# Final-tiles tail: part of the last hidden-layer gating and low-part splitting moved from the Vector engine to ScalarE copies and GpSimd

A Trainium2 kernel in raw Bass, reviewed for correctness before it was run.

## The reference

~~~python
import numpy as np
import jax
import jax.numpy as jnp
def _softmax(x, axis=-1):
    return jax.nn.softmax(x, axis=axis)
def _gelu(x):
    return jax.nn.gelu(x, approximate=True)
def _silu(x):
    return jax.nn.silu(x)
def _sigmoid(x):
    return jax.nn.sigmoid(x)
def _layernorm(x, axis=-1, eps=1e-05):
    m = jnp.mean(x, axis=axis, keepdims=True)
    v = jnp.var(x, axis=axis, keepdims=True)
    return (x - m) / jnp.sqrt(v + eps)
def _scatter_add(tgt, idx, src, axis=0):
    return tgt.at[idx].add(src)
def _segment_sum(src, seg, n):
    return jax.ops.segment_sum(src, seg, n)
kernel_name = 'mk_xattn_ffn_d1_seqx_r4_f7fc60'
def setup_inputs(seed: int=0):
    np.random.seed(seed)
    _w = jnp.asarray
    def _rec_inputs():
        import jax
        import jax.numpy as jnp
        _rk = jax.random.key(seed)
        x = -0.0003929 + 0.9999 * jax.random.normal(jax.random.fold_in(_rk, 1), (4, 1024, 256), jnp.float32)
        _lenS = 1024 - jax.random.randint(jax.random.fold_in(_rk, 7), (4,), 0, max(1, 1024 // 4) + 1, jnp.int32)
        _lenS2 = 154 - jax.random.randint(jax.random.fold_in(_rk, 8), (4,), 0, max(1, 154 // 4) + 1, jnp.int32)
        _ctx_768P = jax.random.normal(jax.random.fold_in(_rk, 11), (4, 16, 192), jnp.float32)
        _ctx_768c = jax.random.dirichlet(jax.random.fold_in(_rk, 511), 0.3 * jnp.ones((16,), jnp.float32), (4, 154))
        _ctx_768t = jnp.einsum('bsk,bkd->bsd', _ctx_768c, _ctx_768P)
        _ctx_768t = _ctx_768t * jax.lax.rsqrt(jnp.mean(jnp.square(_ctx_768t)) + 1e-12) * 0.953939
        ctx_768 = -0.00055796 + 0.999787 * (_ctx_768t + 0.3 * jax.random.normal(jax.random.fold_in(_rk, 611), (4, 154, 192), jnp.float32))
        return (x, ctx_768)
    x, ctx_768 = _rec_inputs()
    def _L0_xattn_setup():
        import jax, jax.numpy as jnp
        import numpy as np
        HEADS = 16
        DIM_HEAD = 64
        SCALE = DIM_HEAD ** (-0.5)
        key = jax.random.key(seed)
        ks = jax.random.split(key, 6)
        B, N, C = (4, 1024, 256)
        M, Cc = (128, 192)
        inner = HEADS * DIM_HEAD
        s = lambda d: d ** (-0.5)
        return {'x': jax.random.normal(ks[0], (B, N, C), jnp.float32), 'context': jax.random.normal(ks[1], (B, M, Cc), jnp.float32), 'Wq': jax.random.normal(ks[2], (C, inner), jnp.float32) * s(C), 'Wk': jax.random.normal(ks[3], (Cc, inner), jnp.float32) * s(Cc), 'Wv': jax.random.normal(ks[4], (Cc, inner), jnp.float32) * s(Cc), 'Wo': jax.random.normal(ks[5], (inner, C), jnp.float32) * s(inner), 'bo': jnp.zeros((C,), jnp.float32)}
    _L0_xattn_all = _L0_xattn_setup()
    _L0_xattn_in = {k: v for k, v in _L0_xattn_all.items() if k in ('Wq', 'Wk', 'Wv', 'Wo', 'bo')}
    del _L0_xattn_all
    def _L0_ffn_setup():
        import jax, jax.numpy as jnp
        import numpy as np
        BLOCK = 16
        _GRID = jnp.array([0.0, 0.5, 1.0, 1.5, 2.0, 3.0, 4.0, 6.0], dtype=jnp.float32)
        _MID = jnp.array([0.25, 0.75, 1.25, 1.75, 2.5, 3.5, 5.0], dtype=jnp.float32)
        def fp4_quant_dequant(x):
            shape = x.shape
            xb = x.reshape(shape[:-1] + (shape[-1] // BLOCK, BLOCK))
            scale = jnp.max(jnp.abs(xb), axis=-1, keepdims=True) / 6.0
            scale = jnp.maximum(scale, jnp.float32(1e-12))
            xn = xb / scale
            idx = jnp.searchsorted(_MID, jnp.abs(xn))
            q = _GRID[idx] * jnp.sign(xn) * scale
            return q.reshape(shape)
        def fp4_linear(x, w):
            xq = fp4_quant_dequant(x)
            wq = fp4_quant_dequant(w)
            return jnp.einsum('bsk,nk->bsn', xq, wq)
        key = jax.random.key(seed)
        k1, k2, k3, k4 = jax.random.split(key, 4)
        H, I = (256, 704)
        x = jax.random.normal(k1, (4, 1024, H), dtype=jnp.float32)
        w_gate = jax.random.normal(k2, (I, H), dtype=jnp.float32) * 0.02
        w_up = jax.random.normal(k3, (I, H), dtype=jnp.float32) * 0.02
        w_down = jax.random.normal(k4, (H, I), dtype=jnp.float32) * 0.02
        return {'x': x, 'w_gate': w_gate, 'w_up': w_up, 'w_down': w_down}
    _L0_ffn_all = _L0_ffn_setup()
    _L0_ffn_in = {k: v for k, v in _L0_ffn_all.items() if k in ('w_gate', 'w_up', 'w_down')}
    del _L0_ffn_all
    return {'x': x, 'ctx_768': ctx_768, 'L0_xattn_Wq': _L0_xattn_in['Wq'], 'L0_xattn_Wk': _L0_xattn_in['Wk'], 'L0_xattn_Wv': _L0_xattn_in['Wv'], 'L0_xattn_Wo': _L0_xattn_in['Wo'], 'L0_xattn_bo': _L0_xattn_in['bo'], 'L0_ffn_w_gate': _L0_ffn_in['w_gate'], 'L0_ffn_w_up': _L0_ffn_in['w_up'], 'L0_ffn_w_down': _L0_ffn_in['w_down']}
def reference(x, ctx_768, L0_xattn_Wq, L0_xattn_Wk, L0_xattn_Wv, L0_xattn_Wo, L0_xattn_bo, L0_ffn_w_gate, L0_ffn_w_up, L0_ffn_w_down):
    import jax
    import jax.numpy as jnp
    def _L0_xattn_ref(x, context, Wq, Wk, Wv, Wo, bo):
        import jax, jax.numpy as jnp
        import numpy as np
        HEADS = 16
        DIM_HEAD = 64
        SCALE = DIM_HEAD ** (-0.5)
        B, N, _ = x.shape
        M = context.shape[1]
        q = (x @ Wq).reshape(B, N, HEADS, DIM_HEAD).transpose(0, 2, 1, 3)
        k = (context @ Wk).reshape(B, M, HEADS, DIM_HEAD).transpose(0, 2, 1, 3)
        v = (context @ Wv).reshape(B, M, HEADS, DIM_HEAD).transpose(0, 2, 1, 3)
        dots = jnp.einsum('bhnd,bhmd->bhnm', q, k) * SCALE
        attn = jax.nn.softmax(dots, axis=-1)
        out = jnp.einsum('bhnm,bhmd->bhnd', attn, v)
        out = out.transpose(0, 2, 1, 3).reshape(B, N, HEADS * DIM_HEAD)
        return out @ Wo + bo
    def _L0_ffn_ref(x, w_gate, w_up, w_down):
        import jax, jax.numpy as jnp
        import numpy as np
        BLOCK = 16
        _GRID = jnp.array([0.0, 0.5, 1.0, 1.5, 2.0, 3.0, 4.0, 6.0], dtype=jnp.float32)
        _MID = jnp.array([0.25, 0.75, 1.25, 1.75, 2.5, 3.5, 5.0], dtype=jnp.float32)
        def fp4_quant_dequant(x):
            shape = x.shape
            xb = x.reshape(shape[:-1] + (shape[-1] // BLOCK, BLOCK))
            scale = jnp.max(jnp.abs(xb), axis=-1, keepdims=True) / 6.0
            scale = jnp.maximum(scale, jnp.float32(1e-12))
            xn = xb / scale
            idx = jnp.searchsorted(_MID, jnp.abs(xn))
            q = _GRID[idx] * jnp.sign(xn) * scale
            return q.reshape(shape)
        def fp4_linear(x, w):
            xq = fp4_quant_dequant(x)
            wq = fp4_quant_dequant(w)
            return jnp.einsum('bsk,nk->bsn', xq, wq)
        gate = fp4_linear(x, w_gate)
        y = fp4_linear(x, w_up)
        h = jax.nn.silu(gate) * y
        return fp4_linear(h, w_down)
    x = x + _L0_xattn_ref(_layernorm(x, axis=-1), ctx_768, L0_xattn_Wq, L0_xattn_Wk, L0_xattn_Wv, L0_xattn_Wo, L0_xattn_bo)
    x = x + _L0_ffn_ref(_layernorm(x, axis=-1), L0_ffn_w_gate, L0_ffn_w_up, L0_ffn_w_down)
    return x
_drawn_inputs = setup_inputs
def setup_inputs(seed=0):
    import zlib
    import numpy as np
    out = dict(_drawn_inputs(seed))
    spreads = {'L0_xattn_bo': (0.0, 0.1)}
    factors = {}
    for name, (base, spread) in spreads.items():
        noise = np.random.default_rng([zlib.crc32(name.encode()), seed]).standard_normal(out[name].shape)
        drawn = base * np.exp(spread * noise) if base else spread * noise
        out[name] = jnp.asarray(drawn.astype(out[name].dtype))
    for name, factor in factors.items():
        out[name] = (out[name] * factor).astype(out[name].dtype)
    return out
~~~

## The kernel before

This version passed the check below.

Parts that the change does not touch are left out, as marked.

~~~python
from contextlib import ExitStack
import concourse.bass as bass
from concourse import mybir
ALU = mybir.AluOpType
ACT = mybir.ActivationFunctionType
AX_X = mybir.AxisListType.X
F32 = mybir.dt.float32
F32R = mybir.dt.float32r
U32 = mybir.dt.uint32
P = 128
BLOCK = 16
EPS = 1e-5
EXPONENT = 0x7F800000
STEP = 1.5 * 2.0**22
TIES_DOWN = 1.0 - 2.0**-22
LEAST_SCALE = 1e-12
def xattn_ffn_kernel(nc: bass.Bass, x, ctx_768, Wq, Wk, Wv, Wo, bo, w_gate, w_up, w_down, out):
    NB, N, C = x.shape
    _, M, CC = ctx_768.shape
    INNER = Wq.shape[1]
    F = w_gate.shape[0]
    D = 64
    H = INNER // D
    SCALE = float(D) ** -0.5
    KT = C // P
    PAIRS = H // 2
    GROUPS = H // 4
    TILES = NB * N // P
    TPB = N // P
    PPB = TPB // 2
    SLOTS = PAIRS
    REM = 32
    MP = P + REM
    UM = 2 * M
    FT = -(-F // P)
    FP = FT * P
    Q = 4
    QF = F // Q
    QB = QF // BLOCK
    CTX_T = -(-NB * M // P)
    CH = CC // 2
# ... lines 42 to 46 left out
    with ExitStack() as stack:
        def sb(name, shape, dt=F32):
            return stack.enter_context(nc.sbuf_tensor(name, shape, dt))
        def sem(name):
            return stack.enter_context(nc.semaphore(name))
# ... lines 52 to 57 left out
        WGU = sb("WGU", [P, KT, 2, 2, F], F32R)
        WD = sb("WD", [P, FT, 2 * C], F32R)
        K_sb = [sb(f"K_{n}", [P, PAIRS, UM], F32R) for n in ("hi", "lo")]
        VT = sb("VT", [P, PAIRS, 2 * MP])
# ... lines 62 to 81 left out
        cuts = [0, C // BLOCK, 2 * C // BLOCK, (2 * C + F) // BLOCK, 2 * (C + F) // BLOCK]
        xsc, xri, hsc, hri = (scales[:, a:b] for a, b in zip(cuts, cuts[1:]))
        xqT = [sb(f"xqT_{n}", [P, KT, P], F32R) for n in ("hi", "lo")]
        eh = sb("eh", [P, FP])
        gu = sb("gu", [P, 2, QF])
        hn, hc = sb("hn", [P, FP]), sb("hc", [P, F])
        xc = hc[:, 0:C]
        hqT = [sb(f"hqT_{n}", [P, FT, P], F32R) for n in ("hi", "lo")]
        probs_rows = probs[:, :, :].rearrange("p h m -> p (h m)")
        Wq_raw = probs_rows[:, 0:KT * INNER].rearrange("p (k n) -> p k n", k=KT)
        VT_rows = VT[:, :, :].rearrange("p u n -> p (u n)")
        ctx_raw = VT_rows[:, 0:CTX_T * CC].rearrange("p (r c) -> p r c", r=CTX_T)
        RAW_IN = [0, 1, 2, 0, 1, 0, 3, 4]
        raw = [eh[:, :], y_xn[:, :], x1_both[:, :, :].rearrange("p i n -> p (i n)"), VT_rows[:, 0:FP], VT_rows[:, FP:2 * FP]]
        raw_c, raw_s = [hc, hn], [hsc[:, :], gu[:, 0, 0:F // BLOCK]]
        T, S, R = TILES - 1, TILES - 2, TILES - 3
        ehT, hnT, hcT = (probs_rows[:, i * FP:(i + 1) * FP] for i in range(3))
        hscT, hriT = (probs_rows[:, 3 * FP + i * F // BLOCK:3 * FP + (i + 1) * F // BLOCK] for i in range(2))
        hqTT = [q_sb[i][:, 0:3, :].rearrange("p u n -> p (u n)").rearrange("p (j n) -> p j n", n=P) for i in range(2)]
        H_PARTS = [(0, 2 * P), (2 * P, 4 * P), (4 * P, F)]
        H_QUARTER = [1, 2, 3]
        def bank(name):
            return stack.enter_context(nc.psum_tensor(name, [P, 512], F32))
        ps_t, ps_q, ps_o, ps_m = (bank(n) for n in ("ps_t", "ps_q", "ps_o", "ps_m"))
        ps_s = [bank("ps_s0"), bank("ps_s1")]
        ps_g = [bank("ps_g0"), bank("ps_g1")]
        ps_gT = ps_s + ps_g
        ps_hT = [ps_q, ps_s[0], ps_g[0]]
        ps_hq = [ps_t, ps_o]
        BANKS = {"q": ps_q, "0": ps_g[0], "1": ps_g[1], "t": ps_t, "o": ps_o}
        FIRST_K = "0"
        def ctx_bank(r):
            return (ps_s[0], ps_s[1], ps_g[0], ps_g[0], ps_m)[r][:, (r == 3) * 2 * P:(r == 3) * 2 * P + 2 * P]
        ld_ctx, ld_rest, ld_w, ld_wo, ld_bo = (sem(n) for n in ("ld_ctx", "ld_rest", "ld_w", "ld_wo", "ld_bo"))
        ld_wk, ld_wv = sem("ld_wk"), sem("ld_wv")
        ld_wq = [sem(f"ld_wq{i}") for i in range(4)]
        ld_raw = [sem(f"ld_raw{i}") for i in range(5)]
        ld_xa = [sem("ld_xa0"), sem("ld_xa1")]
        ld_xr = [sem("ld_xr0"), sem("ld_xr1")]
        st_y = [sem("st_y0"), sem("st_y1")]
        pad_p, ident_p, pow_p, kpad_p = (sem(n) for n in ("pad_p", "ident_p", "pow_p", "kpad_p"))
        pre_mm, pre_ev, wq_hi, wq_lo, ppad_v = (sem(n) for n in ("pre_mm", "pre_ev", "wq_hi", "wq_lo", "ppad_v"))
        raw_v, raw_p, raw_mm, raw_hi, raw_lo = (sem(n) for n in ("raw_v", "raw_p", "raw_mm", "raw_hi", "raw_lo"))
        k_mm, k_hi, k_lo, v_mm, v_ev = (sem(n) for n in ("k_mm", "k_hi", "k_lo", "v_mm", "v_ev"))
        b_mm, b_hi, b_lo = sem("b_mm"), sem("b_hi"), sem("b_lo")
        ln1_v, ln1_p, xln1_a = sem("ln1_v"), sem("ln1_p"), sem("xln1_a")
        xT_mm, xT_hi, xT_lo = sem("xT_mm"), sem("xT_hi"), sem("xT_lo")
        q_mm, q_hi, q_lo = sem("q_mm"), sem("q_hi"), sem("q_lo")
        s_mm, max_v, exp_a, rsum_v, norm_p = (sem(n) for n in ("s_mm", "max_v", "exp_a", "rsum_v", "norm_p"))
        t_mm, pT_hi, pT_lo, o_mm = sem("t_mm"), sem("pT_hi"), sem("pT_lo"), sem("o_mm")
        xr_p, x1_v, ln2_v, ln2_p, xln2_a = (sem(n) for n in ("xr_p", "x1_v", "ln2_v", "ln2_p", "xln2_a"))
        xq_v, xq_p, xqT_mm, xqT_hi, xqT_lo = (sem(n) for n in ("xq_v", "xq_p", "xqT_mm", "xqT_hi", "xqT_lo"))
        gu_mm, th_a, silu_v, h_v = (sem(n) for n in ("gu_mm", "th_a", "silu_v", "h_v"))
        hq_v, hq_p, hqT_mm, hqT_hi, hqT_lo = (sem(n) for n in ("hq_v", "hq_p", "hqT_mm", "hqT_hi", "hqT_lo"))
        d_mm, y_a, y_v = sem("d_mm"), sem("y_a"), sem("y_v")
        am_v, hs_v, hr_v, hr_p, hd_v = (sem(n) for n in ("am_v", "hs_v", "hr_v", "hr_p", "hd_v"))
        hT_mm, hT_hi, hT_lo = sem("hT_mm"), sem("hT_hi"), sem("hT_lo")
        block = stack.enter_context(nc.Block())
        def some(count):
            return not isinstance(count, int) or count > 0
        def schedule(eng, step, finish, first=None):
            if first:
                first(0, ("start", 0))
            else:
                step(0, 0, before=False, gate=False, down=False, out_=False, setup=("start", 0))
            step(0, 1, gate=False, down=False, out_=False, setup=("settle", 0))
            step(1, 0, down=False, out_=False)
            step(1, 1, out_=False)
            step(2, 0)
            step(2, 1)
            for b in range(1, NB):
                step(b * PPB - 1, 0, setup=("v", b))
                step(b * PPB - 1, 1, setup=("k", b))
                step(b * PPB, 0, setup=("roll", b))
                step(b * PPB, 1, setup=("settle", b))
# ... lines 157 to 163 left out
        Q_SLOTS = [{0: 4, 1: 5, 2: 6, 4: 7}, {0: 0, 1: 1, 3: 2, 6: 3}]
# ... lines 165 to 168 left out
        JOBS = {
# ... lines 170 to 179 left out
        B_ORDER = [("A", 0), ("C", 0), ("D", 0), ("A", 1), ("C", 1), ("A", 2), ("C", 2), ("D", 1), ("A", 3), ("C", 3)]
        B_AT = {job: n for n, job in enumerate(B_ORDER)}
        B_JOBS = len(B_ORDER)
        B_NEED = [1, 3, 4, 5, 6, 8, 9, 10]
        KV = PAIRS // 2
# ... lines 185 to 203 left out
        DOWN = FT
        CHUNKS = FT + C // P
        RAW_N = [2 * C] * FT + [F] * (C // P)
        RAW_AT = [0, 1, 3, 5, 6, 8, 11, 14]
        TURN_AT = [3, 4, 5, 7, 9, 12, 14, 15, 18, 19]
        RAW_T = [0]
        for c in range(CHUNKS):
            RAW_T.append(RAW_T[-1] + (1 if c < DOWN else 2))
        RAW_LD = [16 * (2 if c < DOWN else 1) for c in range(CHUNKS)]
# ... lines 213 to 372 left out
        def _(pool):
# ... lines 374 to 379 left out
            pool.memset(hn[:, F:FP], 0.0).then_inc(pad_p, 1)
            def fp4(v, c, scale, done, before, ready, stages=range(3)):
                b = v.rearrange("p (b k) -> p b k", k=BLOCK)
                for i in stages:
# ... lines 384 to 388 left out
                    if i == 1:
                        pool.tensor_tensor(v, v, c, ALU.subtract).then_inc(done, 1)
                    if i == 2:
                        pool.tensor_tensor(b, b, scale.unsqueeze(2).to_broadcast(list(b.shape)), ALU.mult)\
                            .then_inc(done, 1)
            def rstd(mv, rs, nm, ready, done, before):
                pool.wait_ge(*ready)
                pool.tensor_tensor(rs, rs, mv[:, 1:2], ALU.add).then_inc(done, 1)
                pool.tensor_tensor(nm, mv[:, 0:1], minus, ALU.mult).then_inc(done, 1)
                pool.wait_ge(done, before + 2)
                pool.tensor_tensor(rs, rs, pow_arg, ALU.pow).then_inc(done, 1)
                pool.wait_ge(done, before + 3)
                pool.tensor_tensor(nm, nm, rs, ALU.mult).then_inc(done, 1)
            pool.wait_ge(pow_p, 2)
            for n in range(2):
# ... lines 404 to 411 left out
            def normalise(t, u):
                pool.wait_ge(rsum_v, PAIRS * t + u + 1)
                unit = probs[:, 2 * u:2 * u + 2, 0:M]
                pool.tensor_tensor(unit, unit, rsum[:, 2 * u:2 * u + 2].unsqueeze(2)
                                   .to_broadcast([P, 2, M]), ALU.mult).then_inc(norm_p, 1)
            def quantise_hidden(n, stages):
                fp4(hn[:, 0:F], hc[:, :], hsc[:, :], hq_p, 3 * n, (hq_v, 9 * n + 9), stages)
# ... lines 419 to 436 left out
            def scale_x(e):
                pool.wait_ge(xq_v, 6 * e + 4)
                xb = xn.rearrange("p (b k) -> p b k", k=BLOCK)
                pool.tensor_tensor(xb, xb, xri[:, :].unsqueeze(2).to_broadcast(list(xb.shape)), ALU.mult).then_inc(xq_p, 1)
            def step(pair, par, own=True, before=True, gate=True, down=True, out_=True, ahead=True, queries=True,
                     setup=None):
# ... lines 443 to 452 left out
                        add_bias(t)
                    if down and 1 <= k < 4:
                        quantise_hidden(d, (k - 1,))
                    if isinstance(t, int) and t == 1 and k == 0:
                        pool.wait_ge(b_mm, B_JOBS)
                        for c in range(DOWN, CHUNKS):
                            pool.memset(raw[RAW_IN[c]][:, F:FP], 0.0).then_inc(pad_p, 1)
                    if isinstance(t, int) and t == 4 and k == 5:
                        pool.wait_ge(raw_mm, RAW_T[CHUNKS])
                        pool.memset(VT[:, :, :], 0.0).then_inc(pad_p, 1)
                    if own and ahead and k == 3:
                        rstd(mv1, rs1, nm1, (ln1_v, 3 * t + 12), ln1_p, 4 * t + 12)
                    if before and k == 4:
                        rstd(mv2, rs2, nm2, (ln2_v, 3 * e + 3), ln2_p, 4 * e)
                    if before and k == 6:
                        scale_x(e)
                    if before and k == 7:
                        fp4(xn, xc, xsc[:, :], xq_p, 4 * e + 1, (xq_v, 6 * e + 6))
            def finish():
                normalise(T, PAIRS - 1)
                quantise_hidden(R, (0, 1))
                rstd(mv2, rs2, nm2, (ln2_v, 3 * T + 3), ln2_p, 4 * T)
                quantise_hidden(R, (2,))
                quantise_hidden(S, range(3))
                for i, (a, b) in enumerate(H_PARTS[:2]):
                    fp4(hnT[:, a:b], hcT[:, a:b], hscT[:, a // BLOCK:b // BLOCK], hr_p, 3 * i, (hr_v, 3 * i + 3))
            schedule(pool, step, finish, first)
        @block.scalar
        def _(act):
            def hi_part(dst, src, ready, done):
                act.wait_ge(*ready)
                act.activation(dst, src, ACT.Copy).then_inc(done, 1)
            def q_hi_part(pair, u):
                hi_part(q_sb[0][:, u, :], ps_q[:, 0:2 * P], (q_mm, PAIRS * pair + u + 1), q_hi)
            def take_hi(job, b):
                kind, i, bank_ = job
                if kind == "V":
                    act.wait_ge(v_mm, KV * b + i + 1)
                    if i == 0:
                        act.wait_ge(pad_p, 2 if b == 0 else 5)
                    for s in range(2):
                        h = slice(D * s, D * s + D)
                        ins = act.activation(VT[h, 2 * i:2 * i + 2, s * MP:s * MP + M],
                                             pair_of(BANKS[bank_], M)[h], ACT.Copy)
                    ins.then_inc(v_ev, 1)
                if kind == "K":
# ... lines 499 to 501 left out
                    for s in range(2):
                        h = slice(D * s, D * s + D)
                        ins = act.activation(k_dst(0, i, s), pair_of(BANKS[bank_], M)[h], ACT.Copy)
                    ins.then_inc(k_hi, 1)
                if kind in ("A", "C", "D"):
                    hi_part(b_dst(0, kind, i), pair_of(BANKS[bank_], C), (b_mm, job_done(kind, i, b)[1]), b_hi)
            def layer_norm1_out(n, par):
                act.wait_ge(ln1_p, 4 * n + 4)
                act.activation(xa[par][:, :], xa[par][:, :], ACT.Identity, bias=nm1[:, :], scale=rs1[:, :])\
                   .then_inc(xln1_a, 1)
            def context(r):
                rows = min(P, NB * M - r * P)
                cols = slice(r * P, r * P + rows)
                act.activation(ctxT[:, :, cols], ctx_bank(r)[0:CH, :].rearrange("p (k n) -> p k n", k=2)[:, :, 0:rows],
                               ACT.Copy).then_inc(pre_ev, 1)
            def wq_hi_part(i):
                n = slice(i * 2 * P, (i + 1) * 2 * P)
                act.wait_ge(ld_wq[i], 16)
                act.activation(Wq_sb[0][:, :, n], Wq_raw[:, :, n], ACT.Copy, scale=SCALE).then_inc(wq_hi, 1)
            for i in range(4):
                cols = slice(i * 2 * P, (i + 1) * 2 * P)
# ... lines 523 to 550 left out
            def layer_norm2_out(e):
                act.wait_ge(ln2_p, 4 * e + 4)
                if some(e):
                    act.wait_ge(xqT_mm, e)
                act.activation(xn, x1[e % 2], ACT.Identity, bias=nm2[:, :], scale=rs2[:, :]).then_inc(xln2_a, 1)
            def first(t, setup):
                for k in range(SLOTS):
# ... lines 558 to 576 left out
            def step(pair, par, own=True, before=True, gate=True, down=True, out_=True, ahead=True, queries=True,
# ... lines 578 to 580 left out
                for k in range(SLOTS):
# ... lines 582 to 596 left out
                    if gate and 3 <= k < Q + 3:
                        q = k - 3
                        quarter = slice(q * QF, (q + 1) * QF)
                        if q == 0 and not some(f):
                            act.wait_ge(raw_mm, RAW_T[DOWN])
                        elif q == 0:
                            act.wait_ge(hq_v, 9 * f - 2)
                        act.wait_ge(gu_mm, Q * f + q + 1)
                        act.activation(eh[:, quarter], ps_g[q % 2][:, 0:QF], ACT.Tanh, scale=0.5).then_inc(th_a, 1)
                    if before and k == 5:
                        layer_norm2_out(e)
# ... lines 608 to 613 left out
                    if down and k == 2:
                        at = pair - 2 + par
                        act.wait_ge(x1_v, d + 1)
                        if some(at):
                            act.wait_ge(st_y[1 - par], 16 * at)
                        act.activation(y[1 - par], x1[1 - par], ACT.Copy).then_inc(y_a, 1)
            def tanh_gate(n, q, eh_, bank_):
                quarter = slice(q * QF, (q + 1) * QF)
                act.wait_ge(gu_mm, Q * n + q + 1)
                act.activation(eh_[:, quarter], bank_[:, 0:QF], ACT.Tanh, scale=0.5).then_inc(th_a, 1)
            def finish():
                for u in range(PAIRS - 3, PAIRS):
                    weights_hi(T, u)
                hi_part(xqT[0][:, :, :], parts(ps_m, KT), (xqT_mm, S + 1), xqT_hi)
                act.wait_ge(x1_v, R + 1)
                act.wait_ge(st_y[R % 2], 16 * (R // 2))
                act.activation(y[R % 2], x1[R % 2], ACT.Copy).then_inc(y_a, 1)
                act.wait_ge(hq_v, 9 * R + 7)
                for q in range(2):
                    tanh_gate(S, q, eh, ps_g[q % 2])
                act.wait_ge(ln2_p, 4 * T + 4)
                act.wait_ge(xqT_mm, T)
                act.activation(xn, x1[T % 2], ACT.Identity, bias=nm2[:, :], scale=rs2[:, :]).then_inc(xln2_a, 1)
                for q in range(2, Q):
                    tanh_gate(S, q, eh, ps_g[q % 2])
                for r in range(2):
                    hi_part(hqT[0][:, 3 * r:3 * r + 3, :], parts(ps_hq[r], 3), (hqT_mm, 2 * R + r + 1), hqT_hi)
                hi_part(xqT[0][:, :, :], parts(ps_q, KT), (xqT_mm, T + 1), xqT_hi)
                for q in range(Q):
                    tanh_gate(T, q, ehT, ps_gT[q])
                for r in range(2):
                    hi_part(hqT[0][:, 3 * r:3 * r + 3, :], parts(ps_hq[r], 3), (hqT_mm, 2 * S + r + 1), hqT_hi)
                for i in range(3):
                    hi_part(hqTT[0][:, 2 * i:2 * i + 2, :], parts(ps_hT[i], 2), (hT_mm, i + 1), hT_hi)
            schedule(act, step, finish, first)
        @block.vector
        def _(dve):
            def lo_part(dst, src, hi, ready, done):
                dve.wait_ge(*ready)
                dve.tensor_tensor(dst, src, hi.bitcast(F32), ALU.subtract).then_inc(done, 1)
            def q_lo_part(pair, u):
                lo_part(q_sb[1][:, u, :], ps_q[:, 0:2 * P], q_sb[0][:, u, :], (q_hi, PAIRS * pair + u + 1), q_lo)
            def take_lo(job, b):
                kind, i, bank_ = job
                if kind == "K":
                    dve.wait_ge(k_hi, KV * b + i + 1)
                    for s in range(2):
                        h = slice(D * s, D * s + D)
                        ins = dve.tensor_tensor(k_dst(1, i, s), pair_of(BANKS[bank_], M)[h],
                                                k_dst(0, i, s).bitcast(F32), ALU.subtract)
                    ins.then_inc(k_lo, 1)
                if kind in ("A", "C", "D"):
                    lo_part(b_dst(1, kind, i), pair_of(BANKS[bank_], C), b_dst(0, kind, i),
                            (b_hi, job_done(kind, i, b)[1]), b_lo)
            def stats(src, st, mv, rs, ready, v, before):
# ... lines 669 to 676 left out
            def fp4_scales(am, sc, ri, v, before):
                dve.wait_ge(v, before + 1)
                dve.tensor_scalar(sc, am, 1.0 / 6.0, LEAST_SCALE, ALU.mult, ALU.max).then_inc(v, 1)
                dve.wait_ge(v, before + 2)
                dve.reciprocal(ri, sc).then_inc(v, 1)
            def scaled(dst, src, ri, v, before):
                b = src.rearrange("p (b k) -> p b k", k=BLOCK)
                dve.wait_ge(v, before + 3)
                dve.scalar_tensor_tensor(dst.rearrange("p (b k) -> p b k", k=BLOCK), b, TIES_DOWN,
                                         ri.unsqueeze(2).to_broadcast(list(b.shape)), ALU.mult, ALU.mult)\
                    .then_inc(v, 1)
            def power(n_, c, ready, v):
                dve.wait_ge(*ready)
                dve.tensor_scalar(c.bitcast(U32), n_.bitcast(U32), EXPONENT, None, ALU.bitwise_and).then_inc(v, 1)
            def rounder(c, v, before):
                dve.wait_ge(v, before + 5)
                dve.tensor_scalar(c, c, STEP, STEP, ALU.mult, ALU.max).then_inc(v, 1)
            def layer_norm1(n, par, pairs):
                if some(n):
                    dve.wait_ge(xln1_a, n)
                stats(xa[par][:, :], st1, mv1, rs1, (ld_xa[par], 16 * pairs), ln1_v, 3 * n)
            def wq_lo_part(i):
                n = slice(i * 2 * P, (i + 1) * 2 * P)
                dve.wait_ge(wq_hi, i + 1)
                dve.scalar_tensor_tensor(Wq_sb[1][:, :, n], Wq_raw[:, :, n], SCALE, Wq_sb[0][:, :, n].bitcast(F32),
                                         ALU.mult, ALU.subtract).then_inc(wq_lo, 1)
            def chunk_scales(c):
                dve.wait_ge(*raw_loaded(c))
# ... lines 705 to 741 left out
            def silu(n, q):
                quarter = slice(q * QF, (q + 1) * QF)
                dve.wait_ge(th_a, Q * n + q + 1)
                dve.scalar_tensor_tensor(gu[:, q % 2, :], eh[:, quarter], 1.0, ps_g[q % 2][:, 0:QF],
                                         ALU.add, ALU.mult).then_inc(silu_v, 1)
            def hidden(n, q):
                quarter = slice(q * QF, (q + 1) * QF)
                dve.wait_ge(silu_v, Q * n + q + 1)
                dve.scalar_tensor_tensor(eh[:, quarter], ps_g[q % 2][:, QF:2 * QF], 0.5, gu[:, q % 2, :],
                                         ALU.mult, ALU.mult).then_inc(h_v, 1)
            def largest_score(t, k):
                dve.wait_ge(s_mm, PAIRS * t + k + 1)
# ... lines 754 to 756 left out
            def x_scales(e):
# ... lines 758 to 762 left out
                dve.wait_ge(xq_v, 6 * e + 3)
                dve.tensor_scalar(xri[:, :], xri[:, :], TIES_DOWN, None, ALU.mult).then_inc(xq_v, 1)
            def first(t, setup):
                for k in range(SLOTS):
# ... lines 767 to 788 left out
            def step(pair, par, own=True, before=True, gate=True, down=True, out_=True, ahead=True, queries=True,
# ... lines 790 to 792 left out
                for k in range(SLOTS):
# ... lines 794 to 831 left out
                    if down and k == 0:
                        if some(d):
                            dve.wait_ge(hqT_mm, 2 * d)
                        scaled(hn[:, 0:F], eh[:, 0:F], hri[:, :], hq_v, 9 * d + 3)
                        if gate:
                            dve.wait_ge(xq_p, 4 * f + 4)
                        power(hn[:, 0:F], hc[:, :], (hq_v, 9 * d + 7), hq_v)
                    if down and k == 1:
                        rounder(hc[:, :], hq_v, 9 * d + 3)
                    if raw_at(t, k, 1) is not None:
                        chunk_divide(raw_at(t, k, 1))
# ... lines 843 to 852 left out
                        elif not some(e):
                            dve.wait_ge(raw_mm, RAW_T[3])
                        dve.tensor_tensor(x1[1 - par], xr[1 - par][:, :], ps_o[:, 0:C], ALU.add).then_inc(x1_v, 1)
                    if gate and 4 <= k < Q + 4:
                        q = k - 4
                        dve.wait_ge(h_v, Q * f + q + 1)
                        largest(eh[:, q * QF:(q + 1) * QF], hri[:, q * QB:(q + 1) * QB], hq_v)
                    if before and k == 6:
                        if down:
                            dve.wait_ge(hq_p, 3 * d + 2)
                        if isinstance(t, int) and t == 1:
                            dve.wait_ge(raw_p, 3 * 6 + 2)
                        power(xn, xc, (xq_p, 4 * e + 1), xq_v)
                        rounder(xc, xq_v, 6 * e)
                    if gate and k == 7:
                        if some(f):
                            dve.wait_ge(hq_p, 3 * f)
                        fp4_scales(hri[:, :], hsc[:, :], hri[:, :], hq_v, 9 * f + 3)
            def gate_by_up(n, q, eh_, bank_):
                quarter = slice(q * QF, (q + 1) * QF)
                dve.wait_ge(th_a, Q * n + q + 1)
                dve.scalar_tensor_tensor(gu[:, q % 2, :], eh_[:, quarter], 1.0, bank_[:, 0:QF],
                                         ALU.add, ALU.mult).then_inc(silu_v, 1)
                dve.wait_ge(silu_v, Q * n + q + 1)
                dve.scalar_tensor_tensor(eh_[:, quarter], bank_[:, QF:2 * QF], 0.5, gu[:, q % 2, :],
                                         ALU.mult, ALU.mult).then_inc(h_v, 1)
            def largest_of(n, q, eh_, ri, v):
                dve.wait_ge(h_v, Q * n + q + 1)
                largest(eh_[:, q * QF:(q + 1) * QF], ri[:, q * QB:(q + 1) * QB], v)
            def round_fp4(v, c, scale, ready, done, before):
                b = v.rearrange("p (b k) -> p b k", k=BLOCK)
                dve.wait_ge(*ready)
                dve.tensor_tensor(v, v, c, ALU.add).then_inc(done, 1)
                dve.wait_ge(done, before + 1)
                dve.tensor_tensor(v, v, c, ALU.subtract).then_inc(done, 1)
                dve.wait_ge(done, before + 2)
                dve.tensor_tensor(b, b, scale.unsqueeze(2).to_broadcast(list(b.shape)), ALU.mult).then_inc(done, 1)
            def hidden_lo(n, r):
                lo_part(hqT[1][:, 3 * r:3 * r + 3, :], parts(ps_hq[r], 3), hqT[0][:, 3 * r:3 * r + 3, :],
                        (hqT_hi, 2 * n + r + 1), hqT_lo)
            def hidden_part(i):
                a, b = H_PARTS[i]
                ba, bb = a // BLOCK, b // BLOCK
                dve.wait_ge(am_v, H_QUARTER[i] + 1)
                dve.tensor_scalar(hscT[:, ba:bb], hriT[:, ba:bb], 1.0 / 6.0, LEAST_SCALE, ALU.mult, ALU.max)\
                   .then_inc(hs_v, 1)
                dve.wait_ge(hs_v, 2 * i + 1)
                dve.reciprocal(hriT[:, ba:bb], hscT[:, ba:bb]).then_inc(hs_v, 1)
                dve.wait_ge(hs_v, 2 * i + 2)
                scaled(hnT[:, a:b], ehT[:, a:b], hriT[:, ba:bb], hr_v, 3 * (i - 1))
                power(hnT[:, a:b], hcT[:, a:b], (hr_v, 3 * i + 1), hr_v)
                rounder(hcT[:, a:b], hr_v, 3 * (i - 1))
                if i == 2:
                    round_fp4(hnT[:, a:b], hcT[:, a:b], hscT[:, ba:bb], (hr_v, 3 * i + 3), hd_v, 0)
            def hidden_part_lo(i):
                lo_part(hqTT[1][:, 2 * i:2 * i + 2, :], parts(ps_hT[i], 2), hqTT[0][:, 2 * i:2 * i + 2, :],
                        (hT_hi, i + 1), hT_lo)
            def add_y(n, bank_):
                dve.wait_ge(d_mm, n + 1)
                dve.tensor_tensor(x1[n % 2], x1[n % 2], bank_[:, 0:C], ALU.add).then_inc(y_v, 1)
            def finish():
                invert_sums(T, PAIRS - 1)
# ... lines 915 to 919 left out
                dve.wait_ge(hqT_mm, 2 * R)
                scaled(hn[:, 0:F], eh[:, 0:F], hri[:, :], hq_v, 9 * R + 3)
                weights_lo(T, PAIRS - 2)
                dve.wait_ge(xq_p, 4 * S + 4)
                power(hn[:, 0:F], hc[:, :], (hq_v, 9 * R + 7), hq_v)
                rounder(hc[:, :], hq_v, 9 * R + 3)
                weights_lo(T, PAIRS - 1)
                lo_part(xqT[1][:, :, :], parts(ps_m, KT), xqT[0][:, :, :], (xqT_hi, S + 1), xqT_lo)
                dve.wait_ge(o_mm, PAIRS * (T + 1))
                dve.wait_ge(xr_p, T + 1)
                dve.wait_ge(y_a, R + 1)
                dve.tensor_tensor(x1[T % 2], xr[T % 2][:, :], ps_o[:, 0:C], ALU.add).then_inc(x1_v, 1)
                dve.wait_ge(xln2_a, T)
                stats(x1[T % 2], st2, mv2, rs2, (x1_v, T + 1), ln2_v, 3 * T)
                for q in range(2):
                    gate_by_up(S, q, eh, ps_g[q % 2])
                largest_of(S, 0, eh, hri, hq_v)
                dve.wait_ge(xln2_a, T + 1)
                dve.wait_ge(xq_p, 4 * T)
                largest(xn, xri[:, :], xq_v)
                fp4_scales(xri[:, :], xsc[:, :], xri[:, :], xq_v, 6 * T)
                scaled(xn, xn, xri[:, :], xq_v, 6 * T)
                dve.wait_ge(hq_p, 3 * R + 2)
                power(xn, xc, (xq_v, 6 * T + 4), xq_v)
                rounder(xc, xq_v, 6 * T)
                round_fp4(xn, xc, xsc[:, :], (xq_v, 6 * T + 6), xq_v, 6 * T + 6)
                gate_by_up(S, 2, eh, ps_g[0])
                lo_part(xqT[1][:, :, :], parts(ps_q, KT), xqT[0][:, :, :], (xqT_hi, T + 1), xqT_lo)
                gate_by_up(S, 3, eh, ps_g[1])
                for q in range(1, Q):
                    largest_of(S, q, eh, hri, hq_v)
                dve.wait_ge(hq_p, 3 * S)
                fp4_scales(hri[:, :], hsc[:, :], hri[:, :], hq_v, 9 * S + 3)
                hidden_lo(R, 0)
                dve.wait_ge(hqT_mm, 2 * S)
                scaled(hn[:, 0:F], eh[:, 0:F], hri[:, :], hq_v, 9 * S + 3)
                power(hn[:, 0:F], hc[:, :], (hq_v, 9 * S + 7), hq_v)
                rounder(hc[:, :], hq_v, 9 * S + 3)
                hidden_lo(R, 1)
                for q in range(2):
                    gate_by_up(T, q, ehT, ps_gT[q])
                    largest_of(T, q, ehT, hriT, am_v)
                hidden_part(0)
                gate_by_up(T, 2, ehT, ps_gT[2])
                largest_of(T, 2, ehT, hriT, am_v)
                hidden_part(1)
                dve.wait_ge(d_mm, R + 1)
                dve.wait_ge(y_a, R + 1)
                dve.tensor_tensor(y[R % 2], y[R % 2], ps_m[:, 0:C], ALU.add).then_inc(y_v, 1)
                for r in range(2):
                    hidden_lo(S, r)
                gate_by_up(T, 3, ehT, ps_gT[3])
                largest_of(T, 3, ehT, hriT, am_v)
                hidden_part_lo(0)
                hidden_part(2)
                for i in range(1, 3):
                    hidden_part_lo(i)
                add_y(S, ps_m)
                add_y(T, ps_s[1])
            schedule(dve, step, finish, first)
        @block.tensor
        def _(pe):
            m_before = [None]
            def m_free(otherwise, mine):
                wait = (m_before[0] if isinstance(mine[1], int) else None) or otherwise
                if wait:
                    pe.wait_ge(*wait)
                m_before[0] = mine if isinstance(mine[1], int) else None
            def transposes(src, n, done, into=ps_m):
# ... lines 989 to 1124 left out
            def gate_up(f, q):
# ... lines 1126 to 1128 left out
                if some(Q * f + q - 1):
                    pe.wait_ge(h_v, Q * f + q - 1)
                if isinstance(f, int) and f == 0:
                    pe.wait_ge(raw_lo, RAW_T[-(-(q + 1) * QF // P)])
                gate_terms(ps_g[q % 2], q)
            def gate_terms(ps, q):
# ... lines 1135 to 1140 left out
            def down_product(d, otherwise):
                m_free(otherwise, (y_v, d + 1))
                pe.wait_ge(hqT_lo, 2 * d + 2)
                if isinstance(d, int) and d == 0:
                    pe.wait_ge(raw_lo, RAW_T[CHUNKS])
                down_terms(ps_m, *hqT, range(FT)).then_inc(d_mm, 1)
            def down_terms(ps, hi, lo, blocks_):
                for j in blocks_:
# ... lines 1149 to 1156 left out
            def step(pair, par, own=True, before=True, gate=True, down=True, out_=True, ahead=True, queries=True,
# ... lines 1158 to 1161 left out
                for k in range(SLOTS):
# ... lines 1163 to 1176 left out
                    if down and k in (4, 5):
                        r = k - 4
                        if r == 0:
                            pe.wait_ge(hq_p, 3 * d + 3)
                        m_free((xqT_lo, e) if r == 0 else (hqT_lo, 2 * d + 1), (hqT_lo, 2 * d + r + 1))
                        transposes(hn[:, 3 * r * P:3 * (r + 1) * P], 3, hqT_mm)
# ... lines 1183 to 1195 left out
                    if kind == "v" and k < 2:
                        pe.wait_ge(h_v, Q * f)
                    if kind == "k" and k == 7 or kind == "roll" and k >= 6:
                        pe.wait_ge(h_v, Q * f + (Q if k == 7 else Q - 1))
                    if kind in ("v", "k", "start", "roll"):
                        made = [u + 1 for at, u in q_slots(t, par).items() if at <= k]
# ... lines 1202 to 1219 left out
            def finish():
# ... lines 1221 to 1229 left out
                for q in range(Q):
                    gate_up(S, q)
                pe.wait_ge(hq_p, 3 * R + 3)
                pe.wait_ge(pT_lo, PAIRS * TILES)
                pe.wait_ge(x1_v, T + 1)
# ... lines 1235 to 1242 left out
                for q in range(Q):
                    if q >= 2:
                        pe.wait_ge(h_v, Q * S + q + 1)
                    gate_terms(ps_gT[q], q)
                down_product(R, (xqT_lo, S + 1))
                pe.wait_ge(hq_p, 3 * S + 3)
                pe.wait_ge(hqT_lo, 2 * R + 2)
                for r in range(2):
                    transposes(hn[:, 3 * r * P:3 * (r + 1) * P], 3, hqT_mm, ps_hq[r])
                pe.wait_ge(xqT_lo, T + 1)
                part_transposes(0)
                pe.wait_ge(h_v, Q * T + 2)
                busy(ps_s[1], 16)
                m_free(None, (y_v, S + 1))
                pe.wait_ge(hqT_lo, 2 * S + 2)
                down_terms(ps_m, *hqT, range(FT)).then_inc(d_mm, 1)
                pe.wait_ge(hT_lo, 1)
                down_terms(ps_s[1], *hqTT, range(2))
                for i in range(1, 3):
                    pe.wait_ge(h_v, Q * T + 2 * i - 1)
                    part_transposes(i)
                for i in range(1, 3):
# ... lines 1265 to 1269 left out
_INS = ['x', 'ctx_768', 'L0_xattn_Wq', 'L0_xattn_Wk', 'L0_xattn_Wv', 'L0_xattn_Wo', 'L0_xattn_bo',
        'L0_ffn_w_gate', 'L0_ffn_w_up', 'L0_ffn_w_down']
_OUTS = [((4, 1024, 256), 'float32')]
def kernel(**inputs):
# ... lines 1274 to 1279 left out
    for name in _INS:
        a = _np.ascontiguousarray(inputs[name])
        arrays[f"in_{name}_dram"] = a
        args.append(nc.dram_tensor(f"in_{name}_dram", a.shape, _mybir.dt.from_np(a.dtype), kind="ExternalInput").ap())
    for i, (shape, dtype) in enumerate(_OUTS):
        dt = _mybir.dt.from_np(_np.dtype(dtype))
        args.append(nc.dram_tensor(f"out_{i}_dram", shape, dt, kind="ExternalOutput").ap())
# ... lines 1287 to 1290 left out
~~~

## The change

The tail after the last pipelined step is bound by the Vector engine, so the change takes work off it. For tile S, quarters 2 and 3, ScalarE copies half of the up-projection out of PSUM into `upS` and GpSimd does the final product with `gu`. For both halves of tile R and the first half of tile S, ScalarE copies the raw transposed activations into `hq_raw`, and GpSimd subtracts the high part from them to form `hqT[1]`. The staging buffers reuse regions of `probs` and `hc` that are idle at that point, and two new semaphores, `up_a` and `raw_hq_a`, carry the hand-offs.

~~~diff
--- before.py
+++ after.py
@@ -96,8 +96,10 @@
         raw_c, raw_s = [hc, hn], [hsc[:, :], gu[:, 0, 0:F // BLOCK]]
         T, S, R = TILES - 1, TILES - 2, TILES - 3
         ehT, hnT, hcT = (probs_rows[:, i * FP:(i + 1) * FP] for i in range(3))
         hscT, hriT = (probs_rows[:, 3 * FP + i * F // BLOCK:3 * FP + (i + 1) * F // BLOCK] for i in range(2))
+        hq_raw = [hnT[:, 0:3 * P], hnT[:, 3 * P:6 * P], hc[:, 0:3 * P]]
+        upS = [hcT[:, i * QF:(i + 1) * QF] for i in range(2)]
         hqTT = [q_sb[i][:, 0:3, :].rearrange("p u n -> p (u n)").rearrange("p (j n) -> p j n", n=P) for i in range(2)]
         H_PARTS = [(0, 2 * P), (2 * P, 4 * P), (4 * P, F)]
         H_QUARTER = [1, 2, 3]
         def bank(name):
@@ -134,8 +136,9 @@
         gu_mm, th_a, silu_v, h_v = (sem(n) for n in ("gu_mm", "th_a", "silu_v", "h_v"))
         hq_v, hq_p, hqT_mm, hqT_hi, hqT_lo = (sem(n) for n in ("hq_v", "hq_p", "hqT_mm", "hqT_hi", "hqT_lo"))
         d_mm, y_a, y_v = sem("d_mm"), sem("y_a"), sem("y_v")
         am_v, hs_v, hr_v, hr_p, hd_v = (sem(n) for n in ("am_v", "hs_v", "hr_v", "hr_p", "hd_v"))
+        up_a, raw_hq_a = sem("up_a"), sem("raw_hq_a")
         hT_mm, hT_hi, hT_lo = sem("hT_mm"), sem("hT_hi"), sem("hT_lo")
         block = stack.enter_context(nc.Block())
         def some(count):
             return not isinstance(count, int) or count > 0
@@ -467,16 +470,29 @@
                     if before and k == 6:
                         scale_x(e)
                     if before and k == 7:
                         fp4(xn, xc, xsc[:, :], xq_p, 4 * e + 1, (xq_v, 6 * e + 6))
+            def hidden_lo(n, r, done_hi):
+                pool.wait_ge(raw_hq_a, n + 1)
+                pool.wait_ge(hqT_hi, done_hi)
+                pool.tensor_tensor(hqT[1][:, 3 * r:3 * r + 3, :], hq_raw[n].rearrange("p (k n) -> p k n", n=P),
+                                   hqT[0][:, 3 * r:3 * r + 3, :].bitcast(F32), ALU.subtract).then_inc(hqT_lo, 1)
             def finish():
                 normalise(T, PAIRS - 1)
                 quantise_hidden(R, (0, 1))
                 rstd(mv2, rs2, nm2, (ln2_v, 3 * T + 3), ln2_p, 4 * T)
                 quantise_hidden(R, (2,))
+                for q in range(2, Q):
+                    pool.wait_ge(up_a, q - 1)
+                    pool.wait_ge(silu_v, Q * S + q + 1)
+                    pool.tensor_tensor(eh[:, q * QF:(q + 1) * QF], upS[q % 2], gu[:, q % 2, :], ALU.mult).then_inc(h_v, 1)
+                for r in range(2):
+                    hidden_lo(r, r, 2 * R + r + 1)
                 quantise_hidden(S, range(3))
                 for i, (a, b) in enumerate(H_PARTS[:2]):
                     fp4(hnT[:, a:b], hcT[:, a:b], hscT[:, a // BLOCK:b // BLOCK], hr_p, 3 * i, (hr_v, 3 * i + 3))
+                    if i == 0:
+                        hidden_lo(2, 0, 2 * S + 1)
             schedule(pool, step, finish, first)
         @block.scalar
         def _(act):
             def hi_part(dst, src, ready, done):
@@ -635,15 +651,20 @@
                 act.wait_ge(xqT_mm, T)
                 act.activation(xn, x1[T % 2], ACT.Identity, bias=nm2[:, :], scale=rs2[:, :]).then_inc(xln2_a, 1)
                 for q in range(2, Q):
                     tanh_gate(S, q, eh, ps_g[q % 2])
+                    act.activation(upS[q % 2], ps_g[q % 2][:, QF:2 * QF], ACT.Copy, scale=0.5).then_inc(up_a, 1)
                 for r in range(2):
                     hi_part(hqT[0][:, 3 * r:3 * r + 3, :], parts(ps_hq[r], 3), (hqT_mm, 2 * R + r + 1), hqT_hi)
+                    act.activation(hq_raw[r], ps_hq[r][:, 0:3 * P], ACT.Copy).then_inc(raw_hq_a, 1)
                 hi_part(xqT[0][:, :, :], parts(ps_q, KT), (xqT_mm, T + 1), xqT_hi)
                 for q in range(Q):
                     tanh_gate(T, q, ehT, ps_gT[q])
                 for r in range(2):
                     hi_part(hqT[0][:, 3 * r:3 * r + 3, :], parts(ps_hq[r], 3), (hqT_mm, 2 * S + r + 1), hqT_hi)
+                    if r == 0:
+                        act.wait_ge(hq_p, 3 * S + 3)
+                        act.activation(hq_raw[2], ps_hq[0][:, 0:3 * P], ACT.Copy).then_inc(raw_hq_a, 1)
                 for i in range(3):
                     hi_part(hqTT[0][:, 2 * i:2 * i + 2, :], parts(ps_hT[i], 2), (hT_mm, i + 1), hT_hi)
             schedule(act, step, finish, first)
         @block.vector
@@ -867,13 +888,16 @@
                     if gate and k == 7:
                         if some(f):
                             dve.wait_ge(hq_p, 3 * f)
                         fp4_scales(hri[:, :], hsc[:, :], hri[:, :], hq_v, 9 * f + 3)
-            def gate_by_up(n, q, eh_, bank_):
+            def gate_factor(n, q, eh_, bank_):
                 quarter = slice(q * QF, (q + 1) * QF)
                 dve.wait_ge(th_a, Q * n + q + 1)
                 dve.scalar_tensor_tensor(gu[:, q % 2, :], eh_[:, quarter], 1.0, bank_[:, 0:QF],
                                          ALU.add, ALU.mult).then_inc(silu_v, 1)
+            def gate_by_up(n, q, eh_, bank_):
+                quarter = slice(q * QF, (q + 1) * QF)
+                gate_factor(n, q, eh_, bank_)
                 dve.wait_ge(silu_v, Q * n + q + 1)
                 dve.scalar_tensor_tensor(eh_[:, quarter], bank_[:, QF:2 * QF], 0.5, gu[:, q % 2, :],
                                          ALU.mult, ALU.mult).then_inc(h_v, 1)
             def largest_of(n, q, eh_, ri, v):
@@ -942,22 +966,22 @@
                 dve.wait_ge(hq_p, 3 * R + 2)
                 power(xn, xc, (xq_v, 6 * T + 4), xq_v)
                 rounder(xc, xq_v, 6 * T)
                 round_fp4(xn, xc, xsc[:, :], (xq_v, 6 * T + 6), xq_v, 6 * T + 6)
-                gate_by_up(S, 2, eh, ps_g[0])
+                gate_factor(S, 2, eh, ps_g[0])
                 lo_part(xqT[1][:, :, :], parts(ps_q, KT), xqT[0][:, :, :], (xqT_hi, T + 1), xqT_lo)
-                gate_by_up(S, 3, eh, ps_g[1])
+                gate_factor(S, 3, eh, ps_g[1])
                 for q in range(1, Q):
                     largest_of(S, q, eh, hri, hq_v)
                 dve.wait_ge(hq_p, 3 * S)
                 fp4_scales(hri[:, :], hsc[:, :], hri[:, :], hq_v, 9 * S + 3)
-                hidden_lo(R, 0)
                 dve.wait_ge(hqT_mm, 2 * S)
                 scaled(hn[:, 0:F], eh[:, 0:F], hri[:, :], hq_v, 9 * S + 3)
                 power(hn[:, 0:F], hc[:, :], (hq_v, 9 * S + 7), hq_v)
                 rounder(hc[:, :], hq_v, 9 * S + 3)
-                hidden_lo(R, 1)
                 for q in range(2):
+                    if q == 0:
+                        dve.wait_ge(h_v, Q * S + Q)
                     gate_by_up(T, q, ehT, ps_gT[q])
                     largest_of(T, q, ehT, hriT, am_v)
                 hidden_part(0)
                 gate_by_up(T, 2, ehT, ps_gT[2])
@@ -965,10 +989,9 @@
                 hidden_part(1)
                 dve.wait_ge(d_mm, R + 1)
                 dve.wait_ge(y_a, R + 1)
                 dve.tensor_tensor(y[R % 2], y[R % 2], ps_m[:, 0:C], ALU.add).then_inc(y_v, 1)
-                for r in range(2):
-                    hidden_lo(S, r)
+                hidden_lo(S, 1)
                 gate_by_up(T, 3, ehT, ps_gT[3])
                 largest_of(T, 3, ehT, hriT, am_v)
                 hidden_part_lo(0)
                 hidden_part(2)
~~~

## The check

The check is the build for the chip, then a run in the instruction-level simulator with its race detector on. The run must end, and the outputs must be finite and agree with the reference within bounds. The ways it can end:

A. it passes
B. a data race: two accesses to the same memory (SBUF, PSUM or DRAM) that nothing orders, a PSUM bank conflict among them
C. a semaphore race: a wait that different increments can meet, or an increment or clear that is not ordered with a wait and can change what the wait sees
D. deadlock or hang: instructions wait on each other for ever, whether the build finds the cycle, the simulator stops, or the run times out
E. NaN or inf turns up in an output or on the way
F. wrong values: finite, but they differ from the reference by more than the check allows
G. a read of memory that was never written or still holds another tile's data, or an access out of bounds
H. the build refuses the kernel: no space, an operand or instruction that the hardware rules do not allow, or a check of the builder such as low-precision accumulation
I. the chip stops the program with an error

## The review, before the run

The numbers used are T=31, S=30, R=29, Q=4, QF=176, P=128, FP=768. `hnT` is `probs_rows[:, 768:1536]` and `hcT` is `probs_rows[:, 1536:2304]`.

**Least trusted: `hq_raw[0]` and `hq_raw[1]` lie in `hnT`.**
- ScalarE writes them and GpSimd reads them in `hidden_lo(0, 0, ...)` and `hidden_lo(1, 1, ...)`.
- The Vector engine then overwrites the same columns in `scaled(hnT[:, a:b], ...)`. `hidden_part(0)` writes 0:256, inside `hq_raw[0]` (0:384). `hidden_part(1)` writes 256:512, across both buffers.

The Vector engine must therefore wait for GpSimd's two reads. After those reads GpSimd signals through `hqT_lo` 59 and 60, then `hq_p` 91 to 93, then `hr_p`.

The Vector waits before `hidden_part(0)` include these:
- `h_v` 123 and 124. GpSimd raises it in the `upS` loop, before `hidden_lo`.
- `hq_p, 3 * S` = 90, which is also earlier.
- `hqT_mm, 2 * S` = 60, the PE transposes for R.
- `th_a` 125 and 126.
- The engine's own `hq_v`, `silu_v`, `am_v`, `hs_v` and `hr_v`.

The `th_a` path leads through ScalarE to PE's T gate products. The visible waits there are `h_v` 123 and 124. PE waits for `hqT_lo` 60 first in `down_product(R, ...)`, after all four gate products. That reaches the Vector engine as `dve.wait_ge(d_mm, R + 1)`, which stands after `hidden_part(1)`.

The added `dve.wait_ge(h_v, Q * S + Q)` does not help, since `largest_of(S, 3, ...)` already waits for 124. Before the change the Vector engine did `hidden_lo(R, ...)` itself and read PSUM, so no such hazard existed. GpSimd probably finishes first in time, but no visible wait enforces it. Only an extra wait in the omitted PE lines could close this.

**Second doubt: bank sharing.** `tanh_gate(S, q, ...)` raises `th_a`. ScalarE then reads `ps_g[q % 2][:, QF:2 * QF]` for `upS` while `gate_factor` may read columns 0:QF of the same bank. For q=2 nothing orders the two reads. The Trainium skill's PSUM page counts ScalarE and VectorE reads of one bank and quadrant as a collision, even on disjoint columns. Whether the detector flags two reads is uncertain.

**Third doubt: `hqT_lo` for S.** GpSimd adds one in `hidden_lo(2, 0, ...)` and the Vector engine adds one in `hidden_lo(S, 1)`, in no fixed order. The only wait above 60 is for 62, which needs both.

Checked and found safe:
- `upS` against old probabilities: ScalarE runs `weights_hi(T, u)` through the last pair first, which should imply that PE has finished its transposes.
- `upS` against `hcT`: GpSimd's reads end at `h_v` 124, and the Vector engine waits for that before `power` writes `hcT`.
- `eh` and `gu`: GpSimd waits for `silu_v` 123 and 124, and the Vector engine waits for `h_v` before reading `eh` or rewriting `gu`.
- `h_v` values: the Vector engine reaches 122 before `gate_factor(S, 2)` completes, GpSimd adds 123 and 124, and the next Vector increment follows a wait for 124.
- `ps_g` reuse: PE waits for `h_v` 123 and 124, which cover both the copy and the gate read.
- `ps_hq` reuse: PE's wait for `hqT_lo` 60 follows GpSimd's `raw_hq_a` waits.
- `hq_raw[2]` in `hc`: `act.wait_ge(hq_p, 3 * S + 3)` puts the copy after GpSimd's last use of `hc`.
- `hqT[0]` and `hqT[1]` rewritten for S: the S transposes come after `down_product(R, ...)` on PE.
- Deadlock: GpSimd's new waits need ScalarE copies and Vector gates that depend on nothing later in GpSimd's own order.
- Columns 704:768 of `hnT` now hold finite raw values where finite probabilities stood.
- Numerics: scaling by 0.5 first and then multiplying is the same arithmetic, and raw minus high is unchanged.
- GpSimd touches no PSUM. Its float32r output is a small build risk.

Chances: A 14%, B 72%, C 6%, D 2%, E 1%, F 2%, G 1%, H 2%, I 0%.

Forecast: B

## The result

The version failed with a data race.

~~~text
PsumBankConflict: PSUM bank conflict (core 0): DVE READ(ps_g0) and the earlier Activation READ(ps_g0) both use PSUM bank 6, partitions 0-31, and nothing orders them: the earlier instruction is Activation instruction #1347 and engine DVE is only synchronized with Activation instructions through #1346. Two engines may not access one 2048-byte PSUM bank within the same 32-partition quadrant at the same time, reads included and whether or not their bytes overlap (here partitions 0-127 on Activation and 0-127 on DVE): the bank is one single-ported RAM per partition and the hardware does not arbitrate. On trn2 the NEFF runs to completion and NRT reports TRAINIUM_NC_ERROR_TYPE_PSUM_COLLISION (NRT_EXEC_COMPLETED_WITH_ERR, code 1004), a colliding read can return corrupted data and a colliding Activation or DVE write is mostly dropped; measured for every pairing of a PE write, an Activation read or write and a DVE read or write in one block, clean across quadrants and across banks. Order the two with a semaphore wait, or put them on different banks. (neuron-cc's scheduler fences such pairs, in a pass concourse does not run; Tile serializes the accesses to each PSUM bank.)
Prior Instruction I-4711 : ACT Activation out=[dt.float32@probs_set+1536:[[2560, 128], [1, 176]]] in=[dt.float32@ps_g0_set+176:[[512, 128], [1, 176]], 0, 0.5, 0] func=ActivationFunctionType.Copy  update:S[up_a]++1
Current Instruction I-9180 : DVE TensorScalarPtr wait:S[th_a]>=123 out=[dt.float32@gu_set:[[352, 128], [1, 176]]] in=[dt.float32@eh_set+352:[[768, 128], [1, 176]], 1, dt.float32@ps_g0_set:[[512, 128], [1, 176]]] op0=AluOpType.add reverse0=False op1=AluOpType.mult reverse1=False apply_transpose=False is_tensor_scalar_addr=False is_scalar_tensor_tensor=True is_tensor_tensor_scan=False negate_second_output=False  update:S[silu_v]++1
~~~

## The repair

A later version passed the same check. Against the failing version:

~~~diff
--- before.py
+++ after.py
@@ -961,34 +961,37 @@
                 dve.wait_ge(xln2_a, T + 1)
                 dve.wait_ge(xq_p, 4 * T)
                 largest(xn, xri[:, :], xq_v)
                 fp4_scales(xri[:, :], xsc[:, :], xri[:, :], xq_v, 6 * T)
                 scaled(xn, xn, xri[:, :], xq_v, 6 * T)
                 dve.wait_ge(hq_p, 3 * R + 2)
                 power(xn, xc, (xq_v, 6 * T + 4), xq_v)
                 rounder(xc, xq_v, 6 * T)
                 round_fp4(xn, xc, xsc[:, :], (xq_v, 6 * T + 6), xq_v, 6 * T + 6)
+                dve.wait_ge(up_a, 1)
                 gate_factor(S, 2, eh, ps_g[0])
                 lo_part(xqT[1][:, :, :], parts(ps_q, KT), xqT[0][:, :, :], (xqT_hi, T + 1), xqT_lo)
+                dve.wait_ge(up_a, 2)
                 gate_factor(S, 3, eh, ps_g[1])
                 for q in range(1, Q):
                     largest_of(S, q, eh, hri, hq_v)
                 dve.wait_ge(hq_p, 3 * S)
                 fp4_scales(hri[:, :], hsc[:, :], hri[:, :], hq_v, 9 * S + 3)
                 dve.wait_ge(hqT_mm, 2 * S)
                 scaled(hn[:, 0:F], eh[:, 0:F], hri[:, :], hq_v, 9 * S + 3)
                 power(hn[:, 0:F], hc[:, :], (hq_v, 9 * S + 7), hq_v)
                 rounder(hc[:, :], hq_v, 9 * S + 3)
                 for q in range(2):
                     if q == 0:
                         dve.wait_ge(h_v, Q * S + Q)
                     gate_by_up(T, q, ehT, ps_gT[q])
                     largest_of(T, q, ehT, hriT, am_v)
+                dve.wait_ge(hqT_lo, 2 * R + 2)
                 hidden_part(0)
                 gate_by_up(T, 2, ehT, ps_gT[2])
                 largest_of(T, 2, ehT, hriT, am_v)
                 hidden_part(1)
                 dve.wait_ge(d_mm, R + 1)
                 dve.wait_ge(y_a, R + 1)
                 dve.tensor_tensor(y[R % 2], y[R % 2], ps_m[:, 0:C], ALU.add).then_inc(y_v, 1)
                 hidden_lo(S, 1)
                 gate_by_up(T, 3, ehT, ps_gT[3])
~~~

## Which parts matter

Each of these was run through the same check:

- only the part of the repair at lines 970 to 972 (from `gate_factor(S, 2, eh, ps_g[0])`) of the failing version: failed with a data race ("RaceCondition: Single-core race (core 0) / WRITE(probs) without proper synchronization with prior op READ(probs) which is Pool instruction #805, but this WRITE is only synchronized with Pool instructions through #804. / Prior Instruction I-1937 :  PL TensorTensor wait:S[hqT_hi]>=59 out=[dt.float32r@hqT_lo_set:[[768, 128], [1, 384]]] in=[dt.float32@probs_set+768:[[2560, 128], [1, 384]], dt.float32@hqT_hi_set:[[768, 128], [1, 384]]] op=AluOpType.subtract  update:S[hqT_lo]++1")
- only the part of the repair at lines 986 to 986 (from `hidden_part(0)`) of the failing version: failed with a data race, as before

## Why

Two orderings are missing. The tool stopped at the first; with that one repaired, a run stopped at the second.

**The reported conflict.** `TILES` is 32, so S is 30. `QF` is 176 and `FP` is 768. After the change ScalarE runs, for each q in (2, 3):

- `tanh_gate(S, q, eh, ps_g[q % 2])`, which reads columns 0:176 of the bank and raises `th_a`;
- `act.activation(upS[q % 2], ps_g[q % 2][:, QF:2 * QF], ACT.Copy, scale=0.5).then_inc(up_a, 1)`, which reads columns 176:352 of the same bank.

The Vector engine runs `gate_factor(S, 2, eh, ps_g[0])`. Its wait is `dve.wait_ge(th_a, Q * n + q + 1)` = 4·30+2+1 = 123, and it reads `bank_[:, 0:QF]`. The value 123 shows that the tanh is done. It says nothing of the copy behind it.

The message agrees operand by operand. The ScalarE instruction writes `probs_set+1536`, which is the start of `hcT` (2·768), so `upS[0]`, and reads `ps_g0_set+176`. The Vector instruction waits for `S[th_a]>=123` and reads `eh_set+352` (2·176) and `ps_g0_set`. The Vector engine is synchronised through #1346 and the copy is #1347.

Before the change ScalarE's one read of the bank for such a gate product was the tanh, so `th_a` marked its last use of that product. The added copy made `th_a` too early a signal. Only GpSimd waits for `up_a`, the signal after the copy.

For q=3 the wait for `th_a` 124 is also too early by itself, but another wait closes the gap. Between the two gates the Vector engine runs `lo_part(xqT[1][:, :, :], parts(ps_q, KT), ...)`, which waits for `xqT_hi` at T + 1 = 32. ScalarE raises that value after both `upS` copies in its own order, so `gate_factor(S, 3, eh, ps_g[1])` already follows the copy from `ps_g[1]`.

**The second race.** `hq_raw[0]` and `hq_raw[1]` are `hnT[:, 0:3 * P]` and `hnT[:, 3 * P:6 * P]`. GpSimd reads them in `hidden_lo(r, r, 2 * R + r + 1)`. The Vector engine's `hidden_part(0)` writes `hnT` columns 0:256 and `hidden_part(1)` writes 256:512, both through `scaled`.

The added `dve.wait_ge(h_v, Q * S + Q)` covers GpSimd's products, which come before `hidden_lo` in its order. In the partial run the unordered GpSimd read is at `probs_set+768` over 384 columns and waits for `S[hqT_hi]>=59` = 2·29+1. That is `hq_raw[0]`. The printed text does not give the writing instruction. The code, and the repair that cures it, point to `hidden_part(0)`.

**The repair.**

- `dve.wait_ge(up_a, 1)` and `dve.wait_ge(up_a, 2)` put each `gate_factor` after the copy that reads its bank. With these lines alone, the bank conflict is gone and the race on `probs` is reported.
- `dve.wait_ge(hqT_lo, 2 * R + 2)`, a wait for 60, puts `hidden_part(0)` after both GpSimd reads. With this line alone, the run fails with a data race as before.

Both parts are needed. They are real semaphore orderings, so they cure the faults and do not merely silence the checker. They add no cycle: the full repair ran to its end and passed.

**Not settled.** The two `up_a` waits were not run apart. By the code the second adds no order, since the wait for `xqT_hi` 32 before it already covers both copies. Whether `hidden_part(1)` would be reported on its own was not run. One wait before `hidden_part(0)` covers both.

## On a chip

Yes for the bank conflict, whenever the two reads overlap in time: the Trainium skill's PSUM page reports that a ScalarE read and a VectorE read of one bank and quadrant raise the collision error and mostly return wrong data, disjoint columns included. Whether they overlap is not shown: after its wait for `xln2_a` the Vector engine runs a series of operations on `xn` before `gate_factor(S, 2, eh, ps_g[0])`, while ScalarE's next instructions after raising that signal are the tanh and the copy, so the copy may be done by then. The second race would put wrong values into `hqT[1]` if the Vector engine overtook GpSimd; that rests on the code alone.

## The review in hindsight

The letter was right, and both faults were found. The deciding step was to ask what each signal covers: `th_a` covers the tanh and not the copy after it, and `h_v` 124 covers the products and not `hidden_lo`.

The order of trust was the flaw. The bank conflict, which fired first, was put second with "Whether the detector flags two reads is uncertain." The PSUM page cited in the same paragraph counts reads against reads as a collision. `gate_factor(S, 2, eh, ps_g[0])` also stands before `hidden_part(0)` in the Vector engine's order, so that doubt was due to be met first.

"For q=2 nothing orders the two reads" was exact. For q=3 the `lo_part` in between waits for `xqT_hi` 32, which ScalarE raises after both copies; the repair adds a wait there all the same.

The hedge about an extra wait in the omitted PE lines was fair. The partial run with only the `up_a` waits shows that no such wait closes the `hnT` race.

## What to carry to other kernels

When an engine gains a second access after the instruction that raises a semaphore, find every consumer of that semaphore: it no longer marks the engine's last use of the buffer or bank. For PSUM, check each bank and quadrant for two engines, counting read against read and disjoint columns. When work moves to another engine and is staged in a borrowed region, the next writer of that region must be ordered, directly or through other engines' waits, after a signal that the new reader has completed, not after an earlier signal from the same engine. After one race is found, go on looking, because the tool stops at the first.
